# A change to a kernel

A Trainium2 kernel in Tile for eight cores. Each change is traced through the code before it is run; then its result is given, and at the end why.

## The inputs

From the reference program:

~~~python
kernel_name = 'mk_macaron_d1_jaxref_r4_6ec191'
_drawn_inputs = setup_float32
def setup_float32(seed: int=0):
    np.random.seed(seed)
    _w = jnp.asarray
    def _L0_attn_setup():
        import jax, jax.numpy as jnp
        import numpy as np
        import math
        D_MODEL = 256
        NUM_HEADS = 16
        HEAD_DIM = D_MODEL // NUM_HEADS
        key = jax.random.key(0)
        k_x, k_qkv, k_o = jax.random.split(key, 3)
        B, S = (2, 512)
        x = jax.random.normal(k_x, (B, S, D_MODEL), dtype=jnp.float32)
        sigma_qkv = math.sqrt(2.0 / (D_MODEL + 3 * D_MODEL))
        w_qkv = jax.random.truncated_normal(k_qkv, -3.0, 3.0, (3 * D_MODEL, D_MODEL), dtype=jnp.float32) * sigma_qkv
        sigma_o = math.sqrt(2.0 / (D_MODEL + D_MODEL))
        w_out = jax.random.truncated_normal(k_o, -3.0, 3.0, (D_MODEL, D_MODEL), dtype=jnp.float32) * sigma_o
        return {'x': x, 'w_qkv': w_qkv, 'w_out': w_out}
    _L0_attn_in = _L0_attn_setup()
    def _L0_ffn_setup():
        import jax, jax.numpy as jnp
        import numpy as np
        K = 2
        key = jax.random.key(0)
        ks = jax.random.split(key, 9)
        B, S, D, O, E = (4, 256, 256, 256, 8)
        sc = 0.02
        return {'x': jax.random.normal(ks[0], (B, S, D), dtype=jnp.float32), 'gate_w': jax.random.normal(ks[1], (D, E), dtype=jnp.float32) * sc, 'gate_b': jax.random.normal(ks[2], (E,), dtype=jnp.float32) * sc, 'w1': jax.random.normal(ks[3], (E, D, O), dtype=jnp.float32) * sc, 'b1': jax.random.normal(ks[4], (E, O), dtype=jnp.float32) * sc, 'w2': jax.random.normal(ks[5], (E, O, O), dtype=jnp.float32) * sc, 'b2': jax.random.normal(ks[6], (E, O), dtype=jnp.float32) * sc, 'w3': jax.random.normal(ks[7], (E, O, O), dtype=jnp.float32) * sc, 'b3': jax.random.normal(ks[8], (E, O), dtype=jnp.float32) * sc}
    _L0_ffn_in = _L0_ffn_setup()
    _d = {'L0_attn_x': _L0_attn_in['x'], 'L0_attn_w_qkv': _L0_attn_in['w_qkv'], 'L0_attn_w_out': _L0_attn_in['w_out'], 'L0_ffn_gate_w': _L0_ffn_in['gate_w'], 'L0_ffn_gate_b': _L0_ffn_in['gate_b'], 'L0_ffn_w1': _L0_ffn_in['w1'], 'L0_ffn_b1': _L0_ffn_in['b1'], 'L0_ffn_w2': _L0_ffn_in['w2'], 'L0_ffn_b2': _L0_ffn_in['b2'], 'L0_ffn_w3': _L0_ffn_in['w3'], 'L0_ffn_b3': _L0_ffn_in['b3']}
    _x0 = _d['L0_attn_x']
    _d['L0_attn_x'] = jax.random.normal(jax.random.fold_in(jax.random.key(0), 1), (1, 4096, 256), dtype=_x0.dtype)
    del _x0
    return _d
def setup_float32(seed=0):
    import zlib
    import numpy as np
    out = dict(_drawn_inputs(seed))
    spreads = {}
    factors = {'L0_ffn_gate_w': 8.0,
     'L0_ffn_gate_b': 8.0,
     'L0_ffn_w1': 8.0,
     'L0_ffn_b1': 8.0,
     'L0_ffn_w2': 8.0,
     'L0_ffn_b2': 8.0,
     'L0_ffn_w3': 8.0,
     'L0_ffn_b3': 8.0}
    for name, (base, spread) in spreads.items():
        noise = np.random.default_rng([zlib.crc32(name.encode()), seed]).standard_normal(out[name].shape)
        drawn = base * np.exp(spread * noise) if base else spread * noise
        out[name] = jnp.asarray(drawn.astype(out[name].dtype))
    for name, factor in factors.items():
        out[name] = (out[name] * factor).astype(out[name].dtype)
    return out
def setup_inputs():
    return {k: jnp.asarray(v).astype(jnp.bfloat16) for k, v in setup_float32(0).items()}
~~~

## The kernel

This version passes the check below. Parts that the changes do not touch are left out, as marked.

~~~python
from concourse import mybir
import concourse.bass as bass
BF = mybir.dt.bfloat16
F = mybir.dt.float32
U32 = mybir.dt.uint32
ACT = mybir.ActivationFunctionType
ALU = mybir.AluOpType
AX = mybir.AxisListType
ENG = mybir.EngineType
G = [list(range(8))]
EPS = 1e-5
THR = 3.5
MS = {ENG.PE, ENG.Activation, ENG.DVE}
def input_shard_spec():
    return {}
def kernel(tc, ins, outs):
    nc = tc.nc
    out = outs[0]
    ins = {n: t[tuple([slice(None)] * len(t.shape))] for n, t in ins.items()}
    x = ins["L0_attn_x"]
    wq, wo = ins["L0_attn_w_qkv"], ins["L0_attn_w_out"]
    def exchange(*items):
        with tc.collective(replica_groups=G, shared_outs=[d for d, _, _, _ in items], sems=len(items)) as cc:
            incs = [cc.remote_dma_broadcast_einops(d, s, remote_sem=sem, **{mode: pat}) for (d, s, mode, pat), sem in zip(items, cc.sems)]
            for (d, _, _, _), sem, inc in zip(items, cc.sems, incs):
                cc.wait_inc(sem, inc, acquire=[d])
    with tc.sbuf_pool(name="const", bufs=1) as cp, tc.sbuf_pool(name="work", bufs=2) as wp, \
            tc.psum_pool(name="psL", bufs=3) as pL, tc.psum_pool(name="psO", bufs=1) as pO, tc.psum_pool(name="psM", bufs=1) as pM:
        def L(shape, dt=F):
# ... lines 30 to 35 stand in the diff
        nc.scalar.dma_start(out=xb[:], in_=xv[:, bass.ds(pid, 1), :, :].rearrange("p r c d -> p (r c) d"))
        w = cp.tile([128, 8, 3, 2, 256], BF, name="w")
        bnat = cp.tile([8, 3, 256], BF, name="bnat")
        gwb = cp.tile([128, 2, 8], BF, name="gwb")
        b3bc = cp.tile([128, 8, 256], BF, name="b3bc")
        gbb = cp.tile([8, 1], BF, name="gbb")
        for i in range(3):
            nc.sync.dma_start(out=bnat[:, i, :], in_=ins["L0_ffn_b%d" % (i + 1)])
        wqn = cp.tile([128, 6, 256], BF, name="wqn")
        won = cp.tile([128, 2, 256], BF, name="won")
        for e in range(8):
            if e == 4:
                nc.sync.dma_start(out=wqn[:], in_=wq.rearrange("(m p) i -> p m i", p=128))
                nc.sync.dma_start(out=won[:], in_=wo.rearrange("(m p) i -> p m i", p=128))
            for i in range(3):
                nc.sync.dma_start(out=w[:, e, i, :, :], in_=ins["L0_ffn_w%d" % (i + 1)][e].rearrange("(k p) o -> p k o", p=128))
                if e == 0 and i == 0:
                    nc.sync.dma_start(out=gwb[:], in_=ins["L0_ffn_gate_w"].rearrange("(k p) e -> p k e", p=128))
                    nc.sync.dma_start(out=gbb[:], in_=ins["L0_ffn_gate_b"].unsqueeze(1))
            if e == 2:
                b3f = ins["L0_ffn_b3"].rearrange("e o -> (e o)").unsqueeze(0).to_broadcast([128, 2048])
                nc.sync.dma_start(out=b3bc[:].rearrange("p e o -> p (e o)"), in_=b3f)
# ... lines 58 to 60 left out
        ident = cp.tile([128, 128], BF, name="ident")
# ... lines 62 to 64 left out
        zeros = cp.tile([128, 384], BF, name="zeros")
# ... lines 66 to 68 left out
        nc.vector.memset(zeros[:], 0.0)
        nc.vector.memset(ones8f[:], 1.0)
        nc.vector.memset(mhalf[:], -0.5)
        nc.vector.tensor_copy(out=ident[:], in_=identf[:])
# ... lines 73 to 80 left out
        gbf = cp.tile([8, 1], F, name="gbf")
        bT = cp.tile([128, 3, 2, 8], F, name="bT")
        x1 = cp.tile([128, 4, 256], F, name="x1")
        x2 = cp.tile([128, 4, 256], F, name="x2")
        x2b = cp.tile([128, 4, 256], BF, name="x2b")
        hTb = cp.tile([128, 2, 512], BF, name="hTb")
        hTl = cp.tile([128, 2, 512], BF, name="hTl")
# ... lines 88 to 90 left out
        x2all = cp.tile([128, 4, 8, 256], BF, name="x2all")
# ... lines 92 to 94 left out
        QK, V = [], []
        for c in range(4):
            QK.append(cp.tile([128, 2, 8, 128], BF, name="QK%d" % c))
            V.append(cp.tile([128, 8, 48], BF, name="V%d" % c))
# ... lines 99 to 102 left out
        at = [cp.tile([128, 8, 32], BF, name="at%d" % c) for c in range(4)]
        stat1 = cp.tile([8, 1, 2], F, name="stat1")
        stat2 = cp.tile([8, 4, 2], F, name="stat2")
        safe = cp.tile([1, 1], mybir.dt.int32, name="safe")
        h32 = cp.tile([128, 4, 256], F, name="h32")
        def act_copy(o, i):
            nc.scalar.activation(out=o, in_=i, func=ACT.Copy)
        def dve_copy(o, i):
            nc.vector.tensor_copy(out=o, in_=i)
        def warm(k):
            p = M([128, 384])
            for _ in range(k):
                nc.tensor.matmul(p[:], lhsT=zeros[:, :128], rhs=zeros[:], start=True, stop=True)
        def ln_mv(srcs):
            n = len(srcs)
            st = wp.tile([128, 4, 6], F, name="st", bufs=4)
            mv = wp.tile([128, 4, 2], F, name="mv", bufs=4)
            for t in range(n):
                nc.vector.bn_stats(out=st[:, t, :], in_=srcs[t])
            for t in range(n):
                nc.vector.bn_aggr(out=mv[:, t, :], in_=st[:, t, :])
            return mv
        def ln_rs(mv, n, on_pool):
            rs = wp.tile([128, 4], F, name="rs", bufs=4)
            if on_pool:
                nc.gpsimd.tensor_scalar(out=rs[:, :n], in0=mv[:, :n, 1], scalar1=EPS, scalar2=None, op0=ALU.add)
                nc.gpsimd.tensor_tensor(out=rs[:, :n], in0=rs[:, :n], in1=mhalf[:, :n], op=ALU.pow)
            else:
                lv = wp.tile([128, 4], F, name="lv", bufs=4)
                nc.scalar.activation(out=lv[:, :n], in_=mv[:, :n, 1], func=ACT.Ln, bias=epst[:])
                nc.scalar.activation(out=rs[:, :n], in_=lv[:, :n], func=ACT.Exp, scale=-0.5)
# ... lines 134 to 183 stand in the diff
            for hh in (hTb, hTl):
                for k in range(2):
                    nc.tensor.matmul(p[:8, :n], lhsT=gwb[:, k, :], rhs=hh[:, k, c0 : c0 + n], start=i == 0, stop=i == 3)
                    i += 1
            nc.vector.tensor_scalar(out=lT[:, c0 : c0 + n], in0=p[:8, :n], scalar1=gbf[:], scalar2=None, op0=ALU.add)
        def gate2(ps, t0, nt):
            p = ps([128, 4, 8])
            for t in range(nt):
                nc.tensor.transpose(p[:, t, :], lT[:, (t0 + t) * 128 : (t0 + t + 1) * 128], identf[:8, :8])
            dve_copy(lt[:, t0 : t0 + nt, :], p[:, :nt, :])
        def stats(stat, c0, n):
            nm = wp.tile([8, 1], F, name="nm")
            ex = wp.tile([8, 512], F, name="ex", bufs=1)
            nc.vector.reduce_max(out=stat[:, 0:1], in_=lT[:, c0 : c0 + n], axis=AX.X)
# ... lines 198 to 204 stand in the diff
            av = allst[:].rearrange("p r (c f) -> p (r c) f", f=2)
            mz = wp.tile([8, 2], F, name="mz")
            nmg = wp.tile([8, 1], F, name="nmg")
            ew = wp.tile([8, 8 * ns], F, name="ew")
            nc.vector.reduce_max(out=mz[:, 0:1], in_=av[:, :, 0], axis=AX.X)
            nc.vector.tensor_scalar(out=nmg[:], in0=mz[:, 0:1], scalar1=-1.0, scalar2=None, op0=ALU.mult)
            nc.scalar.activation(out=ew[:], in_=av[:, :, 0], func=ACT.Exp, bias=nmg[:])
            yield
            es = wp.tile([8, 8 * ns], F, name="es")
            zs = wp.tile([8, 1], F, name="zs")
            nc.vector.tensor_tensor(out=es[:], in0=ew[:], in1=av[:, :, 1], op=ALU.mult)
            nc.vector.reduce_sum(out=zs[:], in_=es[:], axis=AX.X)
            nc.vector.reciprocal(out=mz[:, 1:2], in_=zs[:])
            dg = wp.tile([8, 2, 8], F, name="dg")
            nc.vector.tensor_tensor(out=dg[:], in0=identf[:8, :8].unsqueeze(1).to_broadcast([8, 2, 8]), in1=mz[:].unsqueeze(2).to_broadcast([8, 2, 8]), op=ALU.mult)
            yield
            p = ps([128, 2, 8])
            nc.tensor.matmul(p[:].rearrange("p a b -> p (a b)"), lhsT=ones8f[:], rhs=dg[:].rearrange("p a b -> p (a b)"), start=True, stop=True)
            a = wp.tile([128, 4, 8], F, name="a")
            nc.vector.tensor_tensor(out=a[:], in0=lt[:], in1=p[:, 0, :].unsqueeze(1).to_broadcast([128, 4, 8]), op=ALU.subtract)
            bcs = wp.tile([128, 8], F, name="bcs")
            dve_copy(bcs[:], p[:, 1, :])
            pr = wp.tile([128, 4, 8], F, name="pr")
            nc.scalar.activation(out=pr[:], in_=a[:], func=ACT.Exp)
            yield
            nc.vector.tensor_tensor(out=pr[:], in0=pr[:], in1=bcs[:].unsqueeze(1).to_broadcast([128, 4, 8]), op=ALU.mult)
            t8 = wp.tile([128, 4, 8], F, name="t8")
            for t in range(4):
                nc.vector.max(out=t8[:, t, :], in_=pr[:, t, :])
            ind = wp.tile([128, 4, 8], F, name="ind")
            nc.vector.tensor_tensor(out=ind[:], in0=pr[:], in1=t8[:, :, 1:2].to_broadcast([128, 4, 8]), op=ALU.is_ge)
# ... lines 236 to 242 stand in the diff
            act_copy(indT[:], p[:])
            box["indT"] = indT
            wt = wp.tile([128, 4, 8], F, name="wt")
            nc.vector.scalar_tensor_tensor(out=wt[:], in0=pr[:], scalar=-1.0, in1=ind[:], op0=ALU.mult, op1=ALU.mult)
            whl = wp.tile([128, 4, 8, 2], BF, name="whl", bufs=1)
            nc.vector.tensor_copy(out=whl[:, :, :, 0], in_=wt[:])
            nc.vector.tensor_tensor(out=whl[:, :, :, 1], in0=wt[:], in1=whl[:, :, :, 0], op=ALU.subtract)
            box["whl"] = whl
            yield
            p = ps([128, 8, 2])
            for t in range(4):
                nc.tensor.matmul(p[:].rearrange("p a b -> p (a b)"), lhsT=ones[:], rhs=whl[:, t].rearrange("p a b -> p (a b)"), start=t == 0, stop=t == 3)
            wsb = wp.tile([128, 8], F, name="wsb")
            nc.vector.tensor_reduce(out=wsb[:], in_=p[:], axis=AX.X, op=ALU.add)
            corr = wp.tile([128, 2, 8], F, name="corr")
# ... lines 258 to 308 stand in the diff
            for hh in range(2):
# ... lines 310 to 345 stand in the diff
            dve_copy(fs[:].rearrange("p a b -> p (a b)"), p[:])
            ok = wp.tile([128, 2], F, name="ok", bufs=1)
# ... lines 348 to 362 stand in the diff
            yield
            hb = wp.tile([128, 256], BF, name="hb", bufs=4)
            ln_apply(hb[:], px[:, c, :], mv, rs, 0)
            yield
            p = ps([128, 2, 128], BF)
            for k in range(2):
                nc.tensor.transpose(p[:, k, :], hb[:, k * 128 : (k + 1) * 128], ident[:])
            hT = wp.tile([128, 2, 128], BF, name="hT")
            dve_copy(hT[:], p[:])
            yield
            p = ps([128, 2, 2, 128])
            for hh in range(2):
# ... lines 375 to 381 stand in the diff
            yield
# ... lines 383 to 389 stand in the diff
        def qk(u, Ps):
            j, T = u
            off = max(0, T - 4 * j)
            lg = L([128, 2, 512])
            wd = 512 - off * 128
            for hh in range(2):
                b = 64 * hh
# ... lines 397 to 405 stand in the diff
            if T == 4 * j:
                ovs[j] = pO.tile([128, 4, 2, 48], F, name="ov")
                nc.tensor.matmul(ovs[j][:].rearrange("p a b c -> p (a b c)"), lhsT=zeros[:, :128], rhs=zeros[:], start=True, stop=False, skip_group_check=True)
            P = Ps.pop(u)
            for qt in range(off, 4):
                for hh in range(2):
                    nc.tensor.matmul(ovs[j][:, qt, hh, :], lhsT=P[:, hh, (qt - off) * 128 : (qt - off + 1) * 128], rhs=V[T // 8][:, T % 8, :], start=False, stop=last, skip_group_check=True)
            if last:
                r = wp.tile([128, 4, 2], F, name="r")
                ov = ovs.pop(j)
                nc.vector.reciprocal(out=r[:], in_=ov[:, :, :, 32])
                for hh in range(2):
                    nc.vector.tensor_tensor(out=Os[j // 2][:, 4 * (j % 2) : 4 * (j % 2) + 4, 16 * hh : 16 * hh + 16], in0=ov[:, :, hh, 16 * hh : 16 * hh + 16], in1=r[:, :, hh : hh + 1].to_broadcast([128, 4, 16]), op=ALU.mult)
        def attend(js, background, finished):
            units = [(j, T) for j in js for T in list(range(4 * j, 4 * j + 4)) + list(range(0, 4 * j))]
            Ps, ovs = {}, {}
            n = len(units)
# ... lines 423 to 437 stand in the diff
            p = ps([128, 2, 128], BF)
            av = at[c][:].rearrange("p r f -> p (r f)")
            for k in range(2):
                nc.tensor.transpose(p[:, k, :], av[:, k * 128 : (k + 1) * 128], ident[:])
            atT = wp.tile([128, 2, 128], BF, name="atT")
            dve_copy(atT[:], p[:])
            yield
            p = ps([128, 256])
            for k in range(2):
                nc.tensor.matmul(p[:], lhsT=atT[:, k, :], rhs=woT[:, k, :], start=k == 0, stop=k == 1)
            nc.vector.tensor_tensor(out=x2[:, c, :], in0=p[:], in1=x1[:, c, :], op=ALU.add)
            mv = ln_mv([x2[:, c, :]])
            rs = ln_rs(mv, 1, not fast)
            yield
            if not fast:
                yield
            h3 = wp.tile([128, 256], F, name="h3")
            ln_apply(h3[:], x2[:, c, :], mv, rs, 0)
            yield
            tr_hl(ps, h3, c, fast)
            if fast:
                act_copy(x2b[:, c, :], x2[:, c, :])
            else:
                nc.gpsimd.tensor_copy(out=x2b[:, c, :], in_=x2[:, c, :])
                exchange((x2all[:, c], x2b[:, c, :], "repeat", "R p f -> S p R f"))
            yield
            gate1(ps, c * 128, 128)
            yield
            gate2(ps, c, 1)
            stats(stat2[:, c], c * 128, 128)
            yield
# ... lines 469 to 527 stand in the diff
                for gidx in range(T // 4 + 1):
                    p = L([128, 2, 512])
                    for hh in range(2):
                        b = 64 * hh
                        nc.tensor.matmul(p[:, hh, :], lhsT=QK[T // 8][b : b + 16, 0, T % 8, :], rhs=QK[gidx // 2][b : b + 16, 1, 4 * (gidx % 2) : 4 * (gidx % 2) + 4, :], start=True, stop=True)
                    wd = min(512, (T - 4 * gidx + 1) * 128)
                    src = p[:, :, :wd]
                    if gidx == T // 4:
                        sc = wp.tile([128, 2, 512], F, name="sc", bufs=1)
                        act_copy(sc[:, :, :wd], src)
                        nc.gpsimd.affine_select(out=sc[:, :, wd - 128 : wd], in_=sc[:, :, wd - 128 : wd], pattern=[[0, 2], [-1, 128]], compare_op=ALU.is_ge, fill=-3.0e38, base=0, channel_multiplier=1)
                        src = sc[:, :, :wd]
                    nc.vector.reduce_max(out=mx[:, :, gidx], in_=src, axis=AX.X)
                m1 = wp.tile([128, 2], F, name="m1")
                nc.vector.reduce_max(out=m1[:], in_=mx[:, :, : T // 4 + 1], axis=AX.X)
                nc.vector.tensor_scalar(out=neg[:, :, T], in0=m1[:], scalar1=-1.0, scalar2=None, op0=ALU.mult)
            for hh in range(2):
                p = M([128, 128], BF)
                nc.tensor.transpose(p[:32, :], neg[:, hh, :], ident[:])
                nt = wp.tile([32, 128], BF, name="nt")
# ... lines 548 to 587 stand in the diff
~~~

## The check

Each version is built for the chip and then run in the instruction-level simulator with its race detector on. The run must end, and the outputs must be finite and agree with the reference within bounds. A version can fail by a data race, a semaphore race, a deadlock, NaN or inf, wrong values, a read of memory that it has not written, or a refusal by the build. The simulator fills memory that was never written with NaN and refuses most reads of bytes that still belong to an earlier tile. Tile gives a tile its slot at its first write; tiles of one tag take their slots in the order in which the code first writes them, while other ready work may be reordered; a deadlock over slots is found when the kernel is built. The race detector takes semaphore waits and drains, with what follows from them, as order. Queue order serves between TensorE's matmuls and transposes, except in the row-tile case below; on another engine it does not order a compute instruction's write after an earlier compute instruction's read, whatever the distance. It also counts as data races, when nothing orders them, two engines on one PSUM bank and 32-partition quadrant, reads included; two matmuls from different row tiles of one tiling mode into one bank and quadrant; and two Pool instructions in which different Q7 cores both read or both write the same 16 partitions, the cores being counted from each operand's start partition. A wait on an engine's compute instruction covers its earlier compute instructions. Most reads of SBUF or PSUM bytes last written under another tensor's name are refused, padding included.

## Change 1, to the kernel above

~~~diff
--- before.py
+++ after.py
@@ -30,6 +30,11 @@
             return pL.tile(shape, dt, name="lg", tag="lg")
         def M(shape, dt=F):
             return pM.tile(shape, dt, name="mm", tag="mm")
+        cache = {}
+        def C(shape, dt, name):
+            if name not in cache:
+                cache[name] = cp.tile(shape, dt, name=name)
+            return cache[name]
         pid = nc.scalar.partition_id()
         xb = cp.tile([128, 4, 256], BF, name="xb")
         xv = x[0].rearrange("(c r p) d -> p r c d", r=8, p=128)
@@ -134,50 +139,64 @@
             return rs
         def ln_apply(dst, src, mv, rs, t):
             nc.vector.tensor_scalar(out=dst, in0=src, scalar1=mv[:, t, 0:1], scalar2=rs[:, t : t + 1], op0=ALU.subtract, op1=ALU.mult)
-        def mlp(ps, t0, nt, split):
+        def mlp(t0, nt, split):
             c0, n = t0 * 128, nt * 128
             hs = {}
             def l12(e, layer):
-                src = hTb[:, :, c0 : c0 + n] if layer == 0 else hs[e, 0][:]
-                p = ps([128, 2, n])
-                h = wp.tile([128, 2, n], BF, name="h%d" % layer, tag="h%d_%d" % (layer, n), bufs=3)
-                for m in range(2):
-                    for k in range(2):
-                        nc.tensor.matmul(p[:, m, :], lhsT=w[:, e, layer, k, m * 128 : (m + 1) * 128], rhs=src[:, k, :], start=k == 0, stop=k == 1)
-                for m in range(2):
-                    bias = bT[:, layer, m, e : e + 1]
-                    if split and not (layer == 1 and m == 1):
-                        nc.scalar.activation(out=h[:, m, :], in_=p[:, m, :], func=ACT.Relu, bias=bias)
-                    else:
-                        nc.vector.tensor_scalar(out=h[:, m, :], in0=p[:, m, :], scalar1=bias, scalar2=0.0, op0=ALU.add, op1=ALU.max)
-                hs[e, layer] = h
+                def mm(p):
+                    src = hTb[:, :, c0 : c0 + n] if layer == 0 else hs[e, 0][:]
+                    for m in range(2):
+                        for k in range(2):
+                            nc.tensor.matmul(p[:, m * n : (m + 1) * n], lhsT=w[:, e, layer, k, m * 128 : (m + 1) * 128], rhs=src[:, k, :], start=k == 0, stop=k == 1)
+                def ev(p):
+                    h = wp.tile([128, 2, n], BF, name="h%d" % layer, tag="h%d_%d" % (layer, n), bufs=3)
+                    for m in range(2):
+                        bias = bT[:, layer, m, e : e + 1]
+                        src = p[:, m * n : (m + 1) * n]
+                        if split and not (layer == 1 and m == 1):
+                            nc.scalar.activation(out=h[:, m, :], in_=src, func=ACT.Relu, bias=bias)
+                        else:
+                            nc.vector.tensor_scalar(out=h[:, m, :], in0=src, scalar1=bias, scalar2=0.0, op0=ALU.add, op1=ALU.max)
+                    hs[e, layer] = h
+                return layer, e, mm, ev
             def l3(e):
-                h = hs.pop((e, 1))
-                hs.pop((e, 0))
-                p = ps([128, nt, 256])
-                for t in range(nt):
-                    for k in range(2):
-                        nc.tensor.matmul(p[:, t, :], lhsT=h[:, k, t * 128 : (t + 1) * 128], rhs=w[:, e, 2, k, :], start=k == 0, stop=k == 1)
-                for t in range(0, nt, 2):
-                    tt = min(2, nt - t)
-                    nc.vector.scalar_tensor_tensor(out=y[:, t0 + t : t0 + t + tt, e, :], in0=p[:, t : t + tt, :], scalar=-1.0, in1=b3bc[:, e, :].unsqueeze(1).to_broadcast([128, tt, 256]), op0=ALU.mult, op1=ALU.min)
+                def mm(p):
+                    h = hs.pop((e, 1))
+                    hs.pop((e, 0))
+                    for t in range(nt):
+                        for k in range(2):
+                            nc.tensor.matmul(p[:, t * 256 : (t + 1) * 256], lhsT=h[:, k, t * 128 : (t + 1) * 128], rhs=w[:, e, 2, k, :], start=k == 0, stop=k == 1)
+                def ev(p):
+                    for t in range(0, nt, 2):
+                        tt = min(2, nt - t)
+                        nc.vector.scalar_tensor_tensor(out=y[:, t0 + t : t0 + t + tt, e, :], in0=p[:, t * 256 : (t + tt) * 256].rearrange("p (t o) -> p t o", t=tt), scalar=-1.0, in1=b3bc[:, e, :].unsqueeze(1).to_broadcast([128, tt, 256]), op0=ALU.mult, op1=ALU.min)
+                return 2, e, mm, ev
+            steps = []
             for s in range(10):
                 if s < 8:
-                    l12(s, 0)
-                    yield 0, s
+                    steps.append(l12(s, 0))
                 if 1 <= s < 9:
-                    l12(s - 1, 1)
-                    yield 1, s - 1
+                    steps.append(l12(s - 1, 1))
                 if s >= 2:
-                    l3(s - 2)
-                    yield 2, s - 2
-        def tr_hl(ps, hsrc, c, act):
-            p = ps([128, 2, 128])
+                    steps.append(l3(s - 2))
+            return steps
+        def run_mlp(steps, ps, cols):
+            for layer, e, mm, ev in steps:
+                p = ps([128, cols])
+                mm(p)
+                ev(p)
+                yield layer, e
+        def tr_mm(p, hsrc):
             for k in range(2):
                 nc.tensor.transpose(p[:, k, :], hsrc[:, k * 128 : (k + 1) * 128], identf[:])
+        def tr_lo(p, c):
             sl = slice(c * 128, (c + 1) * 128)
-            (act_copy if act else dve_copy)(hTb[:, :, sl], p[:])
-            nc.vector.tensor_tensor(out=hTl[:, :, sl], in0=p[:], in1=hTb[:, :, sl], op=ALU.subtract)
+            nc.vector.tensor_tensor(out=hTl[:, :, sl], in0=p, in1=hTb[:, :, sl], op=ALU.subtract)
+        def tr_hl(ps, hsrc, c, act):
+            p = ps([128, 2, 128])[:]
+            tr_mm(p, hsrc)
+            (act_copy if act else dve_copy)(hTb[:, :, c * 128 : (c + 1) * 128], p)
+            tr_lo(p, c)
         def gate1(ps, c0, n):
             p = ps([128, 512])
             i = 0
@@ -198,7 +217,7 @@
             nc.vector.tensor_scalar(out=nm[:], in0=stat[:, 0:1], scalar1=-1.0, scalar2=None, op0=ALU.mult)
             nc.scalar.activation(out=ex[:, :n], in_=lT[:, c0 : c0 + n], func=ACT.Exp, bias=nm[:], accum_out=stat[:, 1:2])
         def send_stats(stat, ns, which):
-            allst = cp.tile([8, 8, 2 * ns], F, name="allst%d" % which)
+            allst = C([8, 8, 2 * ns], F, "allst%d" % which)
             exchange((allst[:], stat[:].rearrange("p c f -> p (c f)"), "repeat", "R p f -> S p R f"))
             return allst
         def route(ps, which, allst, ns, box):
@@ -236,7 +255,7 @@
             indr = wp.tile([128, 4, 16, 8], BF, name="indr", bufs=1)
             nc.vector.tensor_scalar(out=indr[:], in0=ind[:].unsqueeze(2).to_broadcast([128, 4, 16, 8]), scalar1=0.5, scalar2=None, op0=ALU.mult)
             yield
-            indT = cp.tile([128, 4, 128], BF, name="indT%d" % which)
+            indT = C([128, 4, 128], BF, "indT%d" % which)
             p = ps([128, 4, 128], BF)
             for t in range(4):
                 nc.tensor.transpose(p[:, t, :], indr[:, t, :, :].rearrange("p a b -> p (a b)"), ident[:])
@@ -258,51 +277,50 @@
             nc.vector.tensor_tensor(out=corr[:], in0=bT[:, 2], in1=wsb[:].unsqueeze(1).to_broadcast([128, 2, 8]), op=ALU.mult)
             box["corr"] = corr
             yield
+        def vzero():
+            p = pO.tile([128, 2, 8, 12], F, name="ov")
+            nc.tensor.matmul(p[:].rearrange("p a b c -> p (a b c)"), lhsT=zeros[:, :128], rhs=zeros[:, :192], start=True, stop=False, skip_group_check=True)
+            return p
         def vacc(p, whl, e):
-            for m in range(2):
-                for t in range(4):
-                    nc.tensor.matmul(p[:, m, e, 0:2], lhsT=y[:, t, e, m * 128 : (m + 1) * 128], rhs=whl[:, t, e, :], start=t == 0, stop=t == 3)
+            for t in range(4):
+                for m in range(2):
+                    nc.tensor.matmul(p[:, m, e, 0:2], lhsT=y[:, t, e, m * 128 : (m + 1) * 128], rhs=whl[:, t, e, :], start=False, stop=t == 3, skip_group_check=True)
         def vgather(p, corr, which):
             vr = wp.tile([128, 2, 8], F, name="vr")
             nc.vector.tensor_reduce(out=vr[:], in_=p[:, :, :, 0:2], axis=AX.X, op=ALU.add)
-            vs = cp.tile([128, 16], F, name="vs%d" % which)
+            vs = C([128, 16], F, "vs%d" % which)
             nc.vector.tensor_tensor(out=vs[:].rearrange("p (m e) -> p m e", m=2), in0=vr[:], in1=corr[:], op=ALU.subtract)
-            vall = cp.tile([128, 2, 8, 8], F, name="vall%d" % which)
+            vall = C([128, 2, 8, 8], F, "vall%d" % which)
             exchange((vall[:], vs[:].rearrange("p (m e) -> p m e", m=2), "repeat", "R p m e -> S p m R e"))
             return vall
         def vsplit(ps, vall, which):
             p = ps([128, 2, 128])
             for m in range(2):
                 nc.tensor.transpose(p[:64, m, :], vall[:, m].rearrange("p r e -> p (r e)"), identf[:])
-            vh = cp.tile([128, 256], BF, name="vh%d" % which)
+            vh = C([128, 256], BF, "vh%d" % which)
             pf = p[:64].rearrange("p m o -> p (m o)")
             act_copy(vh[:64, :], pf)
             nc.vector.tensor_tensor(out=vh[64:128, :], in0=pf, in1=vh[:64, :], op=ALU.subtract)
             return vh
-        def ffn_rest(g, which, allst, ns, box, psr, vp, gap, extra):
+        def ffn_rest(g, which, allst, ns, box, psr, vp, gap, stride):
             r = route(psr, which, allst, ns, box)
             ready, done, n = [], 0, 0
             for layer, e in g:
                 n += 1
                 if layer == 2:
                     ready.append(e)
-                if n > gap:
-                    if next(r, 0) is None:
-                        continue
-                    if extra:
-                        extra.pop(0)()
-                    while "corr" in box and done < len(ready) - 1:
-                        vacc(vp, box["whl"], done)
-                        done += 1
+                if n > gap and (n - gap) % stride == 0:
+                    next(r, 0)
+                while "whl" in box and done < len(ready) - 1:
+                    vacc(vp, box["whl"], done)
+                    done += 1
             for _ in r:
                 pass
-            for f in extra:
-                f()
             while done < 8:
                 vacc(vp, box["whl"], done)
                 done += 1
-        def wq_tr(k):
-            p = M([128, 6, 128], BF)
+        def wq_tr(k, ps):
+            p = ps([128, 6, 128], BF)
             for m in range(6):
                 nc.tensor.transpose(p[:, m, :], wqn[:, m, k * 128 : (k + 1) * 128], ident[:])
             sv = p[:, 0:4, :].rearrange("p (j m) (s h d) -> p j m s h d", j=2, h=2, d=16)
@@ -310,36 +328,35 @@
                 for j in range(2):
                     (act_copy if j else dve_copy)(wqT[:, k, hh, j, :].rearrange("p (m s d) -> p m s d", m=2, d=16), sv[:, j, :, :, hh])
             act_copy(wvT[:, k, :].rearrange("p (m i) -> p m i", m=2), p[:, 4:6, :])
-        def wo_tr():
-            p = M([128, 2, 2, 128], BF)
+        def wo_tr(ps):
+            p = ps([128, 2, 2, 128], BF)
             for k in range(2):
                 for m in range(2):
                     nc.tensor.transpose(p[:, k, m, :], won[:, m, k * 128 : (k + 1) * 128], ident[:])
             act_copy(woT[:].rearrange("p k (m i) -> p k m i", m=2), p[:])
-        gr = cp.tile([128, 2, 4, 128], BF, name="gr")
-        fr = cp.tile([128, 4], F, name="fr")
-        def bound1():
+        gr = C([128, 2, 4, 128], BF, "gr")
+        fr = C([128, 4], F, "fr")
+        def bound():
             p = M([128, 4, 128])
             for i in range(4):
                 for k in range(2):
                     nc.tensor.matmul(p[:, i, :], lhsT=wqT[:, k, i // 2, i % 2, :], rhs=wqT[:, k, i // 2, i % 2, :], start=k == 0, stop=k == 1)
             nc.vector.tensor_tensor(out=gr[:, 0], in0=p[:], in1=blk[:].unsqueeze(1).to_broadcast([128, 4, 128]), op=ALU.mult)
-        def bound2():
+            yield
             p = M([128, 4, 128])
             for i in range(4):
                 nc.tensor.matmul(p[:, i, :], lhsT=gr[:, 0, i, :], rhs=gr[:, 0, i, :], start=True, stop=True)
             dve_copy(gr[:, 1], p[:])
-        def bound3():
+            yield
             p = M([128, 4, 128])
             for i in range(4):
                 nc.tensor.matmul(p[:, i, :], lhsT=gr[:, 1, i, :], rhs=gr[:, 1, i, :], start=True, stop=True)
             g4 = wp.tile([128, 4, 128], F, name="g4", bufs=1)
             nc.scalar.activation(out=g4[:], in_=p[:], func=ACT.Square)
             nc.vector.reduce_sum(out=fr[:], in_=g4[:], axis=AX.X)
-            frb = cp.tile([128, 4], BF, name="frb")
+            frb = C([128, 4], BF, "frb")
             dve_copy(frb[:], fr[:])
-            return frb
-        def bound4(frb):
+            yield
             p = M([128, 4])
             nc.tensor.matmul(p[:], lhsT=blk[:], rhs=frb[:], start=True, stop=True)
             fs = wp.tile([128, 2, 2], F, name="fs", bufs=1)
@@ -348,15 +365,14 @@
             nc.vector.tensor_tensor(out=ok[:], in0=fs[:, :, 0], in1=fs[:, :, 1], op=ALU.mult)
             okb = wp.tile([128, 2], BF, name="okb", bufs=1)
             nc.vector.tensor_scalar(out=okb[:], in0=ok[:], scalar1=THR, scalar2=None, op0=ALU.is_le)
-            oks = cp.tile([128, 1], BF, name="oks")
+            oks = C([128, 1], BF, "oks")
             nc.vector.tensor_tensor(out=oks[:], in0=okb[:, 0:1], in1=okb[:, 1:2], op=ALU.mult)
-            return oks
-        def bound5(oks):
+            yield
             p = M([1, 1])
             nc.tensor.matmul(p[:], lhsT=oks[:], rhs=ones[:, 0:1], start=True, stop=True)
             dve_copy(safe[:], p[:])
+            yield
         def qkv(px, c, ps, pre):
-            nc.tensor.matmul(px[:, c, :], lhsT=box1["indT"][:, c, :], rhs=box1["vh"][:], start=False, stop=True, skip_group_check=True)
             mv = ln_mv([px[:, c, :]])
             rs = ln_rs(mv, 1, False)
             act_copy(x1[:, c, :], px[:, c, :])
@@ -375,7 +391,7 @@
                 for j in range(2):
                     for k in range(2):
                         nc.tensor.matmul(p[:, hh, j, :], lhsT=wqT[:, k, hh, j, :], rhs=hT[:, k, :], start=k == 0, stop=k == 1)
-            qks = cp.tile([128, 2, 2, 128], BF, name="qks%d" % c)
+            qks = C([128, 2, 2, 128], BF, "qks%d" % c)
             dve_copy(qks[:, 0], p[:, 0])
             (act_copy if pre else dve_copy)(qks[:, 1], p[:, 1])
             exchange(*[(QK[c][64 * hh : 64 * hh + 16], qks[:, hh], "rearrange", "R (S d) x i -> S d x R i") for hh in range(2)])
@@ -383,7 +399,7 @@
             p = ps([128, 256])
             for k in range(2):
                 nc.tensor.matmul(p[:], lhsT=hT[:, k, :], rhs=wvT[:, k, :], start=k == 0, stop=k == 1)
-            vsd = cp.tile([128, 256], BF, name="vsd%d" % c)
+            vsd = C([128, 256], BF, "vsd%d" % c)
             (act_copy if pre else dve_copy)(vsd[:], p[:])
             exchange((V[c][:, :, 0:32], vsd[:].rearrange("p (s f) -> p s f", f=32), "rearrange", "R p S f -> S p R f"))
             yield
@@ -397,9 +413,12 @@
                 nc.tensor.matmul(lg[:, hh, :wd], lhsT=QK[T // 8][b : b + 64, 1, T % 8, :], rhs=QK[j // 2][b : b + 64, 0, 4 * (j % 2) + off : 4 * (j % 2) + 4, :], start=True, stop=True)
             P = wp.tile([128, 2, 512], BF, name="P", bufs=5)
             nc.scalar.activation(out=P[:, :, :wd], in_=lg[:, :, :wd], func=ACT.Exp, scale=0.25)
+            Ps[u] = P
+        def mask(u, Ps):
+            j, T = u
             if T >= 4 * j:
+                P = Ps[u]
                 nc.vector.tensor_tensor(out=P[:, :, :128], in0=P[:, :, :128], in1=cap[:].unsqueeze(1).to_broadcast([128, 2, 128]), op=ALU.min)
-            Ps[u] = P
         def pv(u, Ps, ovs, last):
             j, T = u
             off = max(0, T - 4 * j)
@@ -423,15 +442,19 @@
             qk(units[0], Ps)
             qk(units[1], Ps)
             for b in range(0, n, 2):
+                mask(units[b], Ps)
                 for i in (b + 2, b + 3):
                     if i < n:
                         qk(units[i], Ps)
                 for i in (b, b + 1):
                     last = i == n - 1 or units[i + 1][0] != units[i][0]
+                    if i == b + 1:
+                        mask(units[i], Ps)
                     pv(units[i], Ps, ovs, last)
                     if last:
                         finished(units[i][0])
-                    background()
+                    if i == b:
+                        background()
         def send_out(c):
             exchange((at[c][:], Os[c][:], "rearrange", "R p S f -> S p R f"))
         def piece(c, ps, fast):
@@ -469,59 +492,69 @@
         queue = []
         def background():
             while queue:
-                if next(queue[0], "end") == "end":
-                    queue.pop(0)
-                else:
+                q = queue[0]
+                if isinstance(q, list):
+                    if not q:
+                        queue.pop(0)
+                        continue
+                    p = M([128, 512])
+                    two = [q.pop(0) for _ in range(min(2, len(q)))]
+                    for i, (_, _, mm, _) in enumerate(two):
+                        mm(p[:, 256 * i : 256 * i + 256])
+                    for i, (_, _, _, ev) in enumerate(two):
+                        ev(p[:, 256 * i : 256 * i + 256])
                     return
+                if next(q, "end") != "end":
+                    return
+                queue.pop(0)
+            warm(2)
         def pause(k):
             for _ in range(k):
+                warm(2)
                 yield
         def finished(j):
             c = j // 2
-            if j % 2 == 1 and c > 0:
+            if j % 2 == 1:
                 send_out(c)
                 if c < 3:
-                    queue.extend([pause(5), piece(c, M, False), mlp(M, c, 1, False)])
-        nc.scalar.preload_act_table_set("natural_log_exp_and_others")
-        box1, box2 = {}, {}
-        with tc.manual_schedule(engines=MS):
-            warm(16)
-            mv = ln_mv([xb[:, t, :] for t in range(4)])
-            rs = ln_rs(mv, 4, False)
-            for t in range(4):
-                ln_apply(h32[:, t, :], xb[:, t, :], mv, rs, t)
-                tr_hl(L, h32[:, t, :], t, True)
-                if t == 0:
-                    p = M([128, 3, 2, 8], BF)
-                    for i in range(3):
-                        for m in range(2):
-                            nc.tensor.transpose(p[:, i, m, :], bnat[:, i, m * 128 : (m + 1) * 128], ident[:8, :8])
-                    dve_copy(bT[:], p[:])
-                warm(2)
-            dve_copy(gbf[:], gbb[:])
-            g = mlp(L, 0, 4, True)
-            next(g)
-            gate1(M, 0, 512)
-            next(g)
-            gate2(M, 0, 4)
-            stats(stat1[:, 0], 0, 512)
-            allst = send_stats(stat1, 1, 1)
-            vp = pO.tile([128, 2, 8, 12], F, name="ov")
-            hold = {}
-            ffn_rest(g, 1, allst, 1, box1, M, vp, 3, [lambda: wq_tr(0), lambda: wq_tr(1), wo_tr, bound1, bound2, lambda: hold.update(f=bound3()), lambda: hold.update(o=bound4(hold["f"])), lambda: bound5(hold["o"])])
-            vall = vgather(vp, box1["corr"], 1)
-            px = L([128, 4, 256])
-            for b in range(2):
-                nc.tensor.matmul(px[:, 2 * b : 2 * b + 2, :].rearrange("p c d -> p (c d)"), lhsT=ident[:], rhs=xb[:, 2 * b : 2 * b + 2, :].rearrange("p c d -> p (c d)"), start=True, stop=False, skip_group_check=True)
-            warm(8)
-            box1["vh"] = vsplit(M, vall, 1)
-            q = [qkv(px, c, L if c < 2 else M, c < 2) for c in range(4)]
-            for c in (0, 0, 1, 0, 1, 0, 0, 2, 2, 1, 1, 1, 3, 3):
-                next(q[c])
-            safe_r = nc.values_load(safe[0:1, 0:1], min_val=0, max_val=128)
-            queue.extend([q[2], q[3]])
-            attend([0, 1], background, finished)
-        with tc.If(safe_r < 128):
+                    queue.extend([pause(2), piece(c, M, False), mlp(c, 1, False)])
+        def rest():
+            attend(range(8), background, finished)
+            while queue:
+                background()
+            for _ in piece(3, L, True):
+                pass
+            allst = send_stats(stat2, 4, 2)
+            exchange((x2all[:, 3], x2b[:, 3, :], "repeat", "R p f -> S p R f"))
+            g = run_mlp(mlp(3, 1, True), L, 256)
+            vp = vzero()
+            box2 = {}
+            ffn_rest(g, 2, allst, 4, box2, M, vp, 7, 2)
+            iall = C([128, 4, 8, 128], BF, "iall")
+            vall = vgather(vp, box2["corr"], 2)
+            exchange((iall[:], box2["indT"][:], "repeat", "R p c i -> S p c R i"))
+            def group(i):
+                c, q4 = i // 2, (i % 2) * 4
+                p = L([128, 4, 256])
+                nc.tensor.matmul(p[:, 2:4, :].rearrange("p j d -> p (j d)"), lhsT=ident[:], rhs=x2all[:, c, q4 + 2 : q4 + 4, :].rearrange("p j d -> p (j d)"), start=True, stop=False, skip_group_check=True)
+                return p
+            ps = [group(i) for i in range(3)]
+            warm(4)
+            vh = vsplit(M, vall, 2)
+            ovw = out[0].rearrange("(c r p) d -> p c r d", r=8, p=128)
+            for i in range(8):
+                c, q4 = i // 2, (i % 2) * 4
+                p = ps[i]
+                for j in range(4):
+                    nc.tensor.matmul(p[:, j, :], lhsT=iall[:, c, q4 + j, :], rhs=vh[:], start=j < 2, stop=True, skip_group_check=True)
+                ot = wp.tile([128, 4, 256], BF, name="ot", bufs=4)
+                nc.vector.tensor_tensor(out=ot[:, 0:2, :], in0=p[:, 0:2, :], in1=x2all[:, c, q4 : q4 + 2, :], op=ALU.add)
+                nc.sync.dma_start(out=ovw[:, c, q4 : q4 + 2, :], in_=ot[:, 0:2, :])
+                act_copy(ot[:, 2:4, :], p[:, 2:4, :])
+                nc.sync.dma_start(out=ovw[:, c, q4 + 2 : q4 + 4, :], in_=ot[:, 2:4, :])
+                if i + 3 < 8:
+                    ps.append(group(i + 3))
+        def row_max():
             neg = wp.tile([128, 2, 32], BF, name="neg", bufs=1)
             for T in range(32):
                 mx = wp.tile([128, 2, 8], F, name="mx")
@@ -548,40 +581,54 @@
                 dve_copy(nt[:], p[:32, :])
                 for c in range(4):
                     nc.sync.dma_start(out=QK[c][64 * hh + 16 : 64 * hh + 17, 0, :, :], in_=nt[8 * c : 8 * c + 8, :])
-            attend([0, 1], lambda: None, lambda j: None)
+        nc.scalar.preload_act_table_set("natural_log_exp_and_others")
+        box1 = {}
         with tc.manual_schedule(engines=MS):
-            send_out(0)
-            queue.extend([pause(5), piece(0, M, False), mlp(M, 0, 1, False)])
-            attend([2, 3, 4, 5, 6, 7], background, finished)
-            while queue:
-                background()
-            for _ in piece(3, L, True):
-                pass
-            allst = send_stats(stat2, 4, 2)
-            exchange((x2all[:, 3], x2b[:, 3, :], "repeat", "R p f -> S p R f"))
-            g = mlp(L, 3, 1, True)
-            vp = pO.tile([128, 2, 8, 12], F, name="ov")
-            iall = cp.tile([128, 4, 8, 128], BF, name="iall")
-            ffn_rest(g, 2, allst, 4, box2, M, vp, 8, [lambda: exchange((iall[:], box2["indT"][:], "repeat", "R p c i -> S p c R i"))])
-            vall = vgather(vp, box2["corr"], 2)
-            def group(i):
-                c, q4 = i // 2, (i % 2) * 4
-                p = L([128, 4, 256])
-                nc.tensor.matmul(p[:, 2:4, :].rearrange("p j d -> p (j d)"), lhsT=ident[:], rhs=x2all[:, c, q4 + 2 : q4 + 4, :].rearrange("p j d -> p (j d)"), start=True, stop=False, skip_group_check=True)
-                return p
-            ps = [group(i) for i in range(3)]
-            warm(4)
-            vh = vsplit(M, vall, 2)
-            ovw = out[0].rearrange("(c r p) d -> p c r d", r=8, p=128)
-            for i in range(8):
-                c, q4 = i // 2, (i % 2) * 4
-                p = ps[i]
-                for j in range(4):
-                    nc.tensor.matmul(p[:, j, :], lhsT=iall[:, c, q4 + j, :], rhs=vh[:], start=j < 2, stop=True, skip_group_check=True)
-                ot = wp.tile([128, 4, 256], BF, name="ot", bufs=4)
-                nc.vector.tensor_tensor(out=ot[:, 0:2, :], in0=p[:, 0:2, :], in1=x2all[:, c, q4 : q4 + 2, :], op=ALU.add)
-                nc.sync.dma_start(out=ovw[:, c, q4 : q4 + 2, :], in_=ot[:, 0:2, :])
-                act_copy(ot[:, 2:4, :], p[:, 2:4, :])
-                nc.sync.dma_start(out=ovw[:, c, q4 + 2 : q4 + 4, :], in_=ot[:, 2:4, :])
-                if i + 3 < 8:
-                    ps.append(group(i + 3))
+            warm(12)
+            mv = ln_mv([xb[:, t, :] for t in range(4)])
+            rs = ln_rs(mv, 4, False)
+            pt = []
+            for t in range(4):
+                ln_apply(h32[:, t, :], xb[:, t, :], mv, rs, t)
+                if t % 2 == 0:
+                    p2 = L([128, 2, 512])
+                pt.append(p2[:, t % 2, 0:256].rearrange("p (k i) -> p k i", k=2))
+                tr_mm(pt[t], h32[:, t, :])
+                act_copy(hTb[:, :, t * 128 : (t + 1) * 128], pt[t])
+                warm(1)
+            p = pO.tile([128, 3, 2, 8], BF, name="ov")
+            for i in range(3):
+                for m in range(2):
+                    nc.tensor.transpose(p[:, i, m, :], bnat[:, i, m * 128 : (m + 1) * 128], ident[:8, :8])
+            dve_copy(bT[:], p[:])
+            for t in range(4):
+                tr_lo(pt[t], t)
+            dve_copy(gbf[:], gbb[:])
+            g = run_mlp(mlp(0, 4, True), L, 1024)
+            next(g)
+            gate1(M, 0, 512)
+            next(g)
+            gate2(M, 0, 4)
+            stats(stat1[:, 0], 0, 512)
+            allst = send_stats(stat1, 1, 1)
+            vp = vzero()
+            ffn_rest(g, 1, allst, 1, box1, M, vp, 4, 2)
+            vall = vgather(vp, box1["corr"], 1)
+            px = L([128, 4, 256])
+            for b in range(2):
+                nc.tensor.matmul(px[:, 2 * b : 2 * b + 2, :].rearrange("p c d -> p (c d)"), lhsT=ident[:], rhs=xb[:, 2 * b : 2 * b + 2, :].rearrange("p c d -> p (c d)"), start=True, stop=False, skip_group_check=True)
+            for k in range(2):
+                wq_tr(k, (L, M)[k])
+            wo_tr(L)
+            box1["vh"] = vsplit(M, vall, 1)
+            for c in range(4):
+                nc.tensor.matmul(px[:, c, :], lhsT=box1["indT"][:, c, :], rhs=box1["vh"][:], start=False, stop=True, skip_group_check=True)
+            q = [qkv(px, c, L if c < 2 else M, c < 2) for c in range(4)]
+            for c in (0, 0, 1, 0, 1, 0, 0, 2, 2, 1, 1, 1, 3, 3):
+                next(q[c])
+            queue.extend([q[2], q[3], bound()])
+            rest()
+        safe_r = nc.values_load(safe[0:1, 0:1], min_val=0, max_val=128)
+        with tc.If(safe_r < 128):
+            row_max()
+            rest()
~~~

### Trace

1. Inventory, in diff order.
- `C` caches const tiles by name.
- `mlp` now returns a list of `(layer, e, mm, ev)`; `run_mlp` drives it; `p` becomes flat `[128, cols]`.
- `tr_hl` splits into `tr_mm` and `tr_lo`.
- `allst`, `indT`, `vs`, `vall`, `vh`, `gr`, `fr`, `frb`, `oks`, `qks`, `vsd` and `iall` move to `C`.
- `vzero` zeroes the `ov` bank; `vacc` accumulates with `start=False`; `ffn_rest` takes a stride and drops `extra`.
- `wq_tr` and `wo_tr` take a pool; `bound1..5` become generator `bound`.
- The `indT` matmul leaves `qkv`.
- `mask` leaves `qk`; `attend` calls `background` once per pair.
- `background` runs list steps in pairs in one M bank and warms when idle.
- `finished` includes chunk 0.
- `rest()` holds the attention and second FFN, called once always and once under `tc.If`; `row_max` is named.
- The opening puts four transposes in two L tiles and `bT` in the `ov` slot.

2. PSUM banks. L is `[128, 2, 512]` fp32: 4 KiB, two banks, three slots, so six. `ov` and M are one bank each, making eight. `[128, 1024]` fp32 is again 4 KiB, `M([128, 512])` is 2 KiB, and `wq_tr` in L is 6*128*2 = 1536 bytes. Every new shape fits.

3. Can the paired steps read an `h` not yet written? Both `mm` run before both `ev`. The 24 steps begin L0(0), L0(1), L1(0), L0(2), L1(1), L3(0), L0(3), L1(2).
- First pairs: (L0(0), L0(1)), (L1(0), L0(2)). L1(0) needs `hs[0, 0]`, evacuated one pair earlier.
- Middle: (L1(1), L3(0)); L3(0) needs `hs[0, 1]` from pair two.
- End: (L3(5), L1(7)) at indices 20 and 21, then (L3(6), L3(7)); `hs[7, 1]` comes from index 21.

No pair holds a producer and its consumer, and 24 is even. `mm` and `ev` close over call arguments, so late binding does not bite.

4. Does `start=True` of the second step damage the first, both being in one M bank? The Trainium skill's PSUM page says `first_mm` clears the bits of the whole bank, not its data. Each m group finishes k=0 and k=1 before the next start, and step two begins after step one is complete. Finished sums stay. In L3 with n=512, each 256-column group likewise finishes before its neighbour.

5. `h` slots, bufs=3: `h0(3)` is first written after L1(0) has read `h0(0)`; `h1(3)`'s evacuation follows L3(0), reader of `h1(0)`. Program order is feasible.

6. `vacc` without start. `vzero` writes columns 0..191 through `zeros[:, :192]`, the whole `[128, 2, 8, 12]` tile, with `start=True`; bits are cleared and then set on these columns over four quadrants. Each `p[:, m, e, 0:2]` matmul then adds onto 0. Nothing else starts a group in the `ov` bank before `vgather` reads it. The same skill page's warning about two open groups using `first_mm` in one bank is met: there is one `first_mm`. Sum order changes from m-outer to t-outer, with the same terms.

7. Does `vacc` run before `whl` or `y` exist? The guard is now `"whl" in box`, set after the `whl` writes are emitted, and `done < len(ready) - 1` keeps to experts whose L3 evacuation is emitted. `corr` is first used in `vgather`, after `for _ in r` drains the route.

8. Opening. `p2` tiles: t=0,1 in the first and t=2,3 in the second, one bank per t. `act_copy` reads bank t; `tr_lo` reads `hTb` too, so DVE follows ACT on that bank. `bT` sits in `ov`, copied by DVE before `vzero` takes the slot. `run_mlp` takes the third L slot, then the first, freed by `tr_lo`, which precedes that evacuation on DVE. `hTl` is complete before `gate1`.

9. `px`. It takes an L slot, leaving two for `wq_tr(0)`, `wo_tr` and the c<2 `qkv` pieces, each read before its yield. All four `indT` matmuls now come first, with both banks started over 512 columns by the `ident` matmuls. The list gives c=2 and c=3 two nexts each; the second runs `ln_apply(hb[:], px...)`, so `px` is dead before `attend`.

10. Do QK[2] and QK[3] arrive before use? c=0 and c=1 get five nexts, through the V exchange. `q[2]` and `q[3]` lack three each. j=4 starts at unit 40, with its `qk` emitted around pair 19; about 19 background calls have run and six suffice. `bound` takes the next five, so `safe` is written long before `values_load`.

11. `mask`. For pair b, `mask(units[b])` follows its `qk` from the previous trip and precedes `pv`; `mask(units[b + 1])` precedes its `pv`. 144 units is even. Live P tiles peak at four of five.

12. Does `finished` at j=1 send half-filled data? `pv` with `last` writes `Os[0]` for j=0 and j=1 first. `pause`, `piece(0)` and `mlp(0)` queue after `bound`, and `while queue` flushes before `piece(3)`. `warm` in `background` takes M only when no generator has one open: the printed generators read their M tile before yielding. Parts of `piece` and `route` are left out.

13. The second `rest()`. `C` returns the same tiles, so no const name doubles. Work tiles share tags by name. Re-sent buffers are again `shared_outs`, and `out` is rewritten under Tile's tracked dependencies. `safe` depends on weights that every core holds, so all cores branch alike. Without manual order there, tags still allocate in code order, and that order was feasible for the tiles of steps 5 and 11, so a slot cycle is not likely. Collectives inside an If are new; the Trainium skill does not say whether that is refused. This stays the open risk.

14. If the branch is taken, `row_max` rewrites the QK rows and `rest` recomputes `x2`, `lT`, `y` and `x2all` from `x1` and QK, none of which `rest` alters. The result would be complete.

15. Weighing. No certain fault was met. The riskiest new access is the shared M bank with paired evacuation, closed by groups finishing in sequence and by step 3's pairing. What remains is collectives under `tc.If`, unsettled by any printed line. The forecast is a pass.

Verdict before the run: it passes the check (chance of passing: 71 in 100).

### Result

The version passed the check.

## Why change 1 passed

A near version deadlocked:

~~~text
concourse.bass_interp.DeadlockException: Deadlock detected!
Tile mm_280 (needed by I-281, InstMatmult from kernel.py::120) is waiting for a slot of tag 'mm' (without tag= or offset=, a tile's tag is its name) of pool 'psM' (bufs=1); all of that tag's slots are held by mm_276.
If the tiles on a line above must be live at the same time, raise bufs= for their tag or give some of them another tag.
Core 0, ins I-283, InstMatmult from kernel.py::600 deadlocked waiting for instruction I-281, InstMatmult from kernel.py::120 to start in instruction I-283
[cut]
~~~

From that version to this one:

~~~diff
--- before.py
+++ after.py
@@ -187,15 +187,14 @@
                 ev(p)
                 yield layer, e
-        def tr_mm(ps, hsrc):
-            p = ps([128, 2, 128])
+        def tr_mm(p, hsrc):
             for k in range(2):
                 nc.tensor.transpose(p[:, k, :], hsrc[:, k * 128 : (k + 1) * 128], identf[:])
-            return p
         def tr_lo(p, c):
             sl = slice(c * 128, (c + 1) * 128)
-            nc.vector.tensor_tensor(out=hTl[:, :, sl], in0=p[:], in1=hTb[:, :, sl], op=ALU.subtract)
+            nc.vector.tensor_tensor(out=hTl[:, :, sl], in0=p, in1=hTb[:, :, sl], op=ALU.subtract)
         def tr_hl(ps, hsrc, c, act):
-            p = tr_mm(ps, hsrc)
-            (act_copy if act else dve_copy)(hTb[:, :, c * 128 : (c + 1) * 128], p[:])
+            p = ps([128, 2, 128])[:]
+            tr_mm(p, hsrc)
+            (act_copy if act else dve_copy)(hTb[:, :, c * 128 : (c + 1) * 128], p)
             tr_lo(p, c)
         def gate1(ps, c0, n):
@@ -592,6 +591,9 @@
             for t in range(4):
                 ln_apply(h32[:, t, :], xb[:, t, :], mv, rs, t)
-                pt.append(tr_mm(L if t < 3 else M, h32[:, t, :]))
-                act_copy(hTb[:, :, t * 128 : (t + 1) * 128], pt[t][:])
+                if t % 2 == 0:
+                    p2 = L([128, 2, 512])
+                pt.append(p2[:, t % 2, 0:256].rearrange("p (k i) -> p k i", k=2))
+                tr_mm(pt[t], h32[:, t, :])
+                act_copy(hTb[:, :, t * 128 : (t + 1) * 128], pt[t])
                 warm(1)
             p = pO.tile([128, 3, 2, 8], BF, name="ov")
~~~

The weak place is the opening loop, where each transpose result stays live from its `tr_mm` until the late `tr_lo(pt[t], t)`, with `warm(1)` between. `warm` takes `M([128, 384])`, and `psM` has `bufs=1`. The line that keeps it right is `p2 = L([128, 2, 512])`, taken when `t % 2 == 0`: four results occupy two of the three `lg` slots, one bank each, and `mm` stays free for `warm`. The third `lg` slot serves the first `run_mlp` step.

The near version used `tr_mm(L if t < 3 else M, ...)`, so the t=3 result held the only `mm` slot. The message says mm_280 waits for a slot held by mm_276; by line count `kernel.py::120` is the matmul in `warm`, so mm_280 is the `warm(1)` tile after t=3, and mm_276, the `mm` tile taken just before it, is that result.

The cycle then follows from the code: under `manual_schedule` TensorE stops at that warm matmul, the `bnat` transposes queue behind it, `dve_copy(bT[:], p[:])` waits for them, and `tr_lo`, the last reader of mm_276, stands behind that copy on VectorE. By line count `kernel.py::600` is the `bnat` transpose, so I-283 is that transpose behind the warm matmul. The deciding rule, one slot per tag with `bufs=1`, comes from the code and the message.

No run printed here shows whether the `tc.If` arm was entered.

On a chip. No chip run of this version is shown, and a pass in the simulator leaves that open.

The trace in hindsight. The forecast was right. Step 8 decided it: two `lg` tiles for four transposes, the third slot for `run_mlp`, `bT` in `ov`. It did not set `warm(1)` against the single `mm` slot, which is the risk the near run shows; step 12 made that check only for `background`. Step 8 is also false in "which precedes that evacuation on DVE": `mlp(0, 4, True)` evacuates layer 0 with `nc.scalar.activation`. What matters is that the second step's matmul waits for `tr_lo` to free the first `lg` slot, so the conclusion stands.

Step 6 is false in "Sum order changes from m-outer to t-outer": only the issue order changes. Each `p[:, m, e, 0:2]` still adds t = 0, 1, 2, 3, now onto a written zero.

The counts hold on recounting: 24 steps, 144 units, unit 40 for j=4, 14 `next` calls.

Step 13's doubt is settled as far as the build: collectives inside `tc.If` are accepted. Its arm's values, step 14, are not shown by the result. Step 12 is false in "Parts of `piece` and `route` are left out": their lines are all printed, with the kernel or in the diff, and each PSUM tile they take is read before the next yield.

To carry over. When a change keeps a PSUM tile live past its first reader, list each tile of the same tag first written before its last reader, warm-up matmuls included, and compare with `bufs`, following both engines' order under a manual schedule.
